# Pacing of the gpsimd gather stream: a wait on the chunk semaphores and a scratch memset after every sixth indirect DMA

A Trainium2 kernel in raw Bass, reviewed for correctness before it was run.

## The reference

~~~python
import numpy as np
import jax
import jax.numpy as jnp
def _softmax(x, axis=-1):
    return jax.nn.softmax(x, axis=axis)
def _gelu(x):
    return jax.nn.gelu(x, approximate=True)
def _silu(x):
    return jax.nn.silu(x)
def _sigmoid(x):
    return jax.nn.sigmoid(x)
def _layernorm(x, axis=-1, eps=1e-05):
    m = jnp.mean(x, axis=axis, keepdims=True)
    v = jnp.var(x, axis=axis, keepdims=True)
    return (x - m) / jnp.sqrt(v + eps)
def _scatter_add(tgt, idx, src, axis=0):
    return tgt.at[idx].add(src)
def _segment_sum(src, seg, n):
    return jax.ops.segment_sum(src, seg, n)
kernel_name = 'mk_dlrm_tower_d1_rec_r8_cec4bd'
def setup_inputs(seed: int=0):
    np.random.seed(seed)
    _w = jnp.asarray
    def _rec_inputs():
        import jax
        import jax.numpy as jnp
        _tk = jax.random.key(seed)
        dense_ctx = jax.random.normal(jax.random.fold_in(_tk, 190), (2048, 16), jnp.float32)
        ids = jnp.stack([jax.random.randint(jax.random.fold_in(_tk, 200 + f), (2048,), 0, v, jnp.int32) for f, v in enumerate([1000, 12500, 1000, 1000, 1250, 12500, 125000, 1000, 1250, 12500, 1000, 1000, 1250, 1000, 12500, 12500, 1000, 1000, 12500, 1000, 1000, 1000, 1000, 1000, 1000, 12500, 12500, 12500, 1000, 1000, 1000, 1000])], axis=1)
        tbl_0 = 0.05 * jax.random.normal(jax.random.fold_in(_tk, 500 + 0), (1000, 128), jnp.float32)
        tbl_1 = 0.05 * jax.random.normal(jax.random.fold_in(_tk, 500 + 1), (12500, 128), jnp.float32)
        tbl_2 = 0.05 * jax.random.normal(jax.random.fold_in(_tk, 500 + 2), (1000, 128), jnp.float32)
        tbl_3 = 0.05 * jax.random.normal(jax.random.fold_in(_tk, 500 + 3), (1000, 128), jnp.float32)
        tbl_4 = 0.05 * jax.random.normal(jax.random.fold_in(_tk, 500 + 4), (1250, 128), jnp.float32)
        tbl_5 = 0.05 * jax.random.normal(jax.random.fold_in(_tk, 500 + 5), (12500, 128), jnp.float32)
        tbl_6 = 0.05 * jax.random.normal(jax.random.fold_in(_tk, 500 + 6), (125000, 128), jnp.float32)
        tbl_7 = 0.05 * jax.random.normal(jax.random.fold_in(_tk, 500 + 7), (1000, 128), jnp.float32)
        tbl_8 = 0.05 * jax.random.normal(jax.random.fold_in(_tk, 500 + 8), (1250, 128), jnp.float32)
        tbl_9 = 0.05 * jax.random.normal(jax.random.fold_in(_tk, 500 + 9), (12500, 128), jnp.float32)
        tbl_10 = 0.05 * jax.random.normal(jax.random.fold_in(_tk, 500 + 10), (1000, 128), jnp.float32)
        tbl_11 = 0.05 * jax.random.normal(jax.random.fold_in(_tk, 500 + 11), (1000, 128), jnp.float32)
        tbl_12 = 0.05 * jax.random.normal(jax.random.fold_in(_tk, 500 + 12), (1250, 128), jnp.float32)
        tbl_13 = 0.05 * jax.random.normal(jax.random.fold_in(_tk, 500 + 13), (1000, 128), jnp.float32)
        tbl_14 = 0.05 * jax.random.normal(jax.random.fold_in(_tk, 500 + 14), (12500, 128), jnp.float32)
        tbl_15 = 0.05 * jax.random.normal(jax.random.fold_in(_tk, 500 + 15), (12500, 128), jnp.float32)
        tbl_16 = 0.05 * jax.random.normal(jax.random.fold_in(_tk, 500 + 16), (1000, 128), jnp.float32)
        tbl_17 = 0.05 * jax.random.normal(jax.random.fold_in(_tk, 500 + 17), (1000, 128), jnp.float32)
        tbl_18 = 0.05 * jax.random.normal(jax.random.fold_in(_tk, 500 + 18), (12500, 128), jnp.float32)
        tbl_19 = 0.05 * jax.random.normal(jax.random.fold_in(_tk, 500 + 19), (1000, 128), jnp.float32)
        tbl_20 = 0.05 * jax.random.normal(jax.random.fold_in(_tk, 500 + 20), (1000, 128), jnp.float32)
        tbl_21 = 0.05 * jax.random.normal(jax.random.fold_in(_tk, 500 + 21), (1000, 128), jnp.float32)
        tbl_22 = 0.05 * jax.random.normal(jax.random.fold_in(_tk, 500 + 22), (1000, 128), jnp.float32)
        tbl_23 = 0.05 * jax.random.normal(jax.random.fold_in(_tk, 500 + 23), (1000, 128), jnp.float32)
        tbl_24 = 0.05 * jax.random.normal(jax.random.fold_in(_tk, 500 + 24), (1000, 128), jnp.float32)
        tbl_25 = 0.05 * jax.random.normal(jax.random.fold_in(_tk, 500 + 25), (12500, 128), jnp.float32)
        tbl_26 = 0.05 * jax.random.normal(jax.random.fold_in(_tk, 500 + 26), (12500, 128), jnp.float32)
        tbl_27 = 0.05 * jax.random.normal(jax.random.fold_in(_tk, 500 + 27), (12500, 128), jnp.float32)
        tbl_28 = 0.05 * jax.random.normal(jax.random.fold_in(_tk, 500 + 28), (1000, 128), jnp.float32)
        tbl_29 = 0.05 * jax.random.normal(jax.random.fold_in(_tk, 500 + 29), (1000, 128), jnp.float32)
        tbl_30 = 0.05 * jax.random.normal(jax.random.fold_in(_tk, 500 + 30), (1000, 128), jnp.float32)
        tbl_31 = 0.05 * jax.random.normal(jax.random.fold_in(_tk, 500 + 31), (1000, 128), jnp.float32)
        _rk = jax.random.fold_in(_tk, 7)
        W_top1 = 0.0441942 * jax.random.normal(jax.random.fold_in(_tk, 801), (512, 512), jnp.float32)
        W_top2 = 0.0441942 * jax.random.normal(jax.random.fold_in(_tk, 802), (512, 256), jnp.float32)
        W_top3 = 0.0625 * jax.random.normal(jax.random.fold_in(_tk, 803), (256, 1), jnp.float32)
        b_top1 = jnp.zeros((512,), jnp.float32)
        b_top2 = jnp.zeros((256,), jnp.float32)
        return (dense_ctx, ids, tbl_0, tbl_1, tbl_2, tbl_3, tbl_4, tbl_5, tbl_6, tbl_7, tbl_8, tbl_9, tbl_10, tbl_11, tbl_12, tbl_13, tbl_14, tbl_15, tbl_16, tbl_17, tbl_18, tbl_19, tbl_20, tbl_21, tbl_22, tbl_23, tbl_24, tbl_25, tbl_26, tbl_27, tbl_28, tbl_29, tbl_30, tbl_31, W_top1, b_top1, W_top2, b_top2, W_top3)
    dense_ctx, ids, tbl_0, tbl_1, tbl_2, tbl_3, tbl_4, tbl_5, tbl_6, tbl_7, tbl_8, tbl_9, tbl_10, tbl_11, tbl_12, tbl_13, tbl_14, tbl_15, tbl_16, tbl_17, tbl_18, tbl_19, tbl_20, tbl_21, tbl_22, tbl_23, tbl_24, tbl_25, tbl_26, tbl_27, tbl_28, tbl_29, tbl_30, tbl_31, W_top1, b_top1, W_top2, b_top2, W_top3 = _rec_inputs()
    def _L0_rec_setup():
        import jax, jax.numpy as jnp
        import numpy as np
        B, F, D = (2048, 32, 128)
        key = jax.random.key(seed)
        inputs = jax.random.normal(key, (B, F, D), dtype=jnp.float32)
        return {'inputs': inputs}
    _L0_rec_all = _L0_rec_setup()
    _L0_rec_in = {k: v for k, v in _L0_rec_all.items() if k in ()}
    del _L0_rec_all
    return {'dense_ctx': dense_ctx, 'ids': ids, 'tbl_0': tbl_0, 'tbl_1': tbl_1, 'tbl_2': tbl_2, 'tbl_3': tbl_3, 'tbl_4': tbl_4, 'tbl_5': tbl_5, 'tbl_6': tbl_6, 'tbl_7': tbl_7, 'tbl_8': tbl_8, 'tbl_9': tbl_9, 'tbl_10': tbl_10, 'tbl_11': tbl_11, 'tbl_12': tbl_12, 'tbl_13': tbl_13, 'tbl_14': tbl_14, 'tbl_15': tbl_15, 'tbl_16': tbl_16, 'tbl_17': tbl_17, 'tbl_18': tbl_18, 'tbl_19': tbl_19, 'tbl_20': tbl_20, 'tbl_21': tbl_21, 'tbl_22': tbl_22, 'tbl_23': tbl_23, 'tbl_24': tbl_24, 'tbl_25': tbl_25, 'tbl_26': tbl_26, 'tbl_27': tbl_27, 'tbl_28': tbl_28, 'tbl_29': tbl_29, 'tbl_30': tbl_30, 'tbl_31': tbl_31, 'W_top1': W_top1, 'b_top1': b_top1, 'W_top2': W_top2, 'b_top2': b_top2, 'W_top3': W_top3}
def reference(dense_ctx, ids, tbl_0, tbl_1, tbl_2, tbl_3, tbl_4, tbl_5, tbl_6, tbl_7, tbl_8, tbl_9, tbl_10, tbl_11, tbl_12, tbl_13, tbl_14, tbl_15, tbl_16, tbl_17, tbl_18, tbl_19, tbl_20, tbl_21, tbl_22, tbl_23, tbl_24, tbl_25, tbl_26, tbl_27, tbl_28, tbl_29, tbl_30, tbl_31, W_top1, b_top1, W_top2, b_top2, W_top3):
    import jax
    import jax.numpy as jnp
    def _L0_rec_ref(inputs):
        import jax, jax.numpy as jnp
        import numpy as np
        B, F, D = (2048, 32, 128)
        dot_products = jnp.einsum('bfd,bgd->bfg', inputs, inputs)
        num_feas = inputs.shape[1]
        iu, ju = jnp.triu_indices(num_feas, k=1)
        return dot_products[:, iu, ju]
    e = jnp.stack([tbl_0[ids[:, 0]], tbl_1[ids[:, 1]], tbl_2[ids[:, 2]], tbl_3[ids[:, 3]], tbl_4[ids[:, 4]], tbl_5[ids[:, 5]], tbl_6[ids[:, 6]], tbl_7[ids[:, 7]], tbl_8[ids[:, 8]], tbl_9[ids[:, 9]], tbl_10[ids[:, 10]], tbl_11[ids[:, 11]], tbl_12[ids[:, 12]], tbl_13[ids[:, 13]], tbl_14[ids[:, 14]], tbl_15[ids[:, 15]], tbl_16[ids[:, 16]], tbl_17[ids[:, 17]], tbl_18[ids[:, 18]], tbl_19[ids[:, 19]], tbl_20[ids[:, 20]], tbl_21[ids[:, 21]], tbl_22[ids[:, 22]], tbl_23[ids[:, 23]], tbl_24[ids[:, 24]], tbl_25[ids[:, 25]], tbl_26[ids[:, 26]], tbl_27[ids[:, 27]], tbl_28[ids[:, 28]], tbl_29[ids[:, 29]], tbl_30[ids[:, 30]], tbl_31[ids[:, 31]]], axis=1)
    z = _L0_rec_ref(e)
    z = z.reshape(z.shape[0], -1)
    h = jnp.concatenate([z, dense_ctx], axis=1)
    h = jnp.maximum(h @ W_top1 + b_top1, 0.0)
    h = jnp.maximum(h @ W_top2 + b_top2, 0.0)
    y = h @ W_top3
    return y
_drawn_inputs = setup_inputs
def setup_inputs(seed=0):
    import zlib
    import numpy as np
    out = dict(_drawn_inputs(seed))
    spreads = {'b_top1': (0.0, 0.1), 'b_top2': (0.0, 0.1)}
    factors = {}
    for name, (base, spread) in spreads.items():
        noise = np.random.default_rng([zlib.crc32(name.encode()), seed]).standard_normal(out[name].shape)
        drawn = base * np.exp(spread * noise) if base else spread * noise
        out[name] = jnp.asarray(drawn.astype(out[name].dtype))
    for name, factor in factors.items():
        out[name] = (out[name] * factor).astype(out[name].dtype)
    return out
~~~

## The kernel before

This version passed the check below.

~~~python
from contextlib import ExitStack
import concourse.bass as bass
from concourse import mybir
F32 = mybir.dt.float32
F32R = mybir.dt.float32r
I32 = mybir.dt.int32
ALU = mybir.AluOpType
ACT = mybir.ActivationFunctionType
P = 128
N_FEAT = 32
N_DENSE = 16
HALF = N_FEAT // 2
N_SEL = 12
SEL_ROWS = 1000
SEL_K = 8
SEL_P = SEL_ROWS // SEL_K
SEL_P16 = SEL_P // 16 * 16
K_HALF = SEL_K // 2
N_GATH = N_FEAT - N_SEL
CHUNK = 4
CHUNKS = [(c, min(CHUNK, N_GATH - c)) for c in range(0, N_GATH, CHUNK)]
NC = len(CHUNKS)
PAIR = 2 * P
UNITS = N_SEL // 2
UNIT_SLOTS = 3
RAW_SLOTS = 4
def feature_slots(shapes):
    small = [f for f in range(N_FEAT) if shapes[f][0] == SEL_ROWS]
    selected = small[:N_SEL]
    return selected, [f for f in range(N_FEAT) if f not in selected]
def weight_rows(slots):
    def pair(a, b):
        i, j = sorted((slots[a], slots[b]))
        return i * N_FEAT - i * (i + 1) // 2 + j - i - 1
    n_pairs = N_FEAT * (N_FEAT - 1) // 2
    rows = []
    for g in [8 * k + e + 2 * j for k in range(2) for e in range(2) for j in range(4)]:
        for f in range(N_FEAT):
            h = f - HALF
            if f < HALF:
                rows.append(pair(f, g + HALF))
            elif h < g:
                rows.append(pair(f, g + HALF))
            elif h > g:
                rows.append(pair(g, h))
            else:
                rows.append(n_pairs + g)
    return rows
def dlrm_tower(nc, dense, ids, ids_selected, tables_selected, tables_gathered,
               w1, b1, w2, b2, w3, identity, row_numbers, upper_mask, out):
    n_samples = ids.shape[0]
    n_tiles = n_samples // P
    n_pairs = n_tiles // 2
    last = n_pairs - 1
    h1_n, h2_n = w2.shape
    K1, K2, K3 = w1.shape[0] // P, h1_n // P, h2_n // P
    assert n_pairs >= 3 and (K1, K2, K3) == (4, 4, 2) and NC == 5 and UNITS == 6 and n_pairs >= 4
    with ExitStack() as ctx:
        def sb(name, shape, dt=F32):
            return ctx.enter_context(nc.sbuf_tensor(name, shape, dt))
        def psum(name, shape, dt=F32):
            return ctx.enter_context(nc.psum_tensor(name, shape, dt))
        def sem(name):
            return ctx.enter_context(nc.semaphore(name))
        rows_T = sb("rows_T", [P, 2, P, N_FEAT])
        table_hi = sb("table_hi", [P, N_SEL, SEL_K, P], F32R)
        table_lo = sb("table_lo", [P, N_SEL, SEL_K, P], F32R)
        gathered = sb("gathered", [P, 2, N_GATH, P])
        onehot = sb("onehot", [P, 2, K_HALF, 2, PAIR], F32R)
        id_rows = sb("id_rows", [P, UNIT_SLOTS, 2, PAIR], I32)
        tile_ids = sb("tile_ids", [P, n_tiles, N_GATH], I32)
        dense_sb = sb("dense_sb", [P, n_tiles, 2, N_DENSE])
        ident = sb("ident", [P, P])
        row_no = sb("row_no", [P, SEL_K])
        dense_now = sb("dense_now", [P, 2, N_DENSE])
        upper = sb("upper", [P, HALF // 2, HALF], I32)
        diagonal = sb("diagonal", [P, HALF // 2, HALF])
        pairs = sb("pairs", [P, 2, 2, HALF, N_FEAT])
        w1_sb = sb("w1_sb", [P, K1, h1_n])
        w2_sb = sb("w2_sb", [P, K2, h2_n])
        w3_sb = sb("w3_sb", [P, K3])
        b1_sb = sb("b1_sb", [P, K2])
        b2_sb = sb("b2_sb", [P, K3])
        x0 = sb("x0", [P, K1, PAIR])
        x1 = sb("x1", [P, K2, PAIR])
        x2 = sb("x2", [P, K3, PAIR])
        y_sb = sb("y_sb", [1, PAIR])
        raw_slots = [pairs[:, 0, :, :, :].rearrange("p h g f -> p (h g f)"),
                     pairs[:, 1, :, :, :].rearrange("p h g f -> p (h g f)"),
                     x0[:, :, :].rearrange("p k s -> p (k s)"),
                     x1[:, :, :].rearrange("p k s -> p (k s)")]
        def raw(f):
            return raw_slots[f % RAW_SLOTS]
        sel_ps = psum("sel_ps", [P, 2, 2, PAIR])
        gram_ps = psum("gram_ps", [P, 4 * 16 * N_FEAT])
        work_ps = psum("work_ps", [P, 2, CHUNK, P])
        chunk_bank = [0, 1, 0, 0, 1, 1, 1, 1, 1, 1]
        pairs_bank = [1, 0]
        def layer_ps(bank, n):
            return work_ps[:, bank, 2 * n:2 * n + 2, :].rearrange("p a s -> p (a s)")
        def blocks():
            return gram_ps[:, :].rearrange("p (s q g e) -> p q g e s", q=4, g=HALF, e=2)
        row_no_in = sem("row_no_in")
        ident_in = sem("ident_in")
        consts_in = sem("consts_in")
        weights_in = sem("weights_in")
        table_in = [sem(f"table_in{f}") for f in range(N_SEL)]
        id_row_in = [sem(f"id_row_in{s}") for s in range(UNIT_SLOTS)]
        first_ids_in = sem("first_ids_in")
        tile_ids_in = sem("tile_ids_in")
        chunk_in = [[sem(f"chunk_in{b}_{c}") for c in range(NC)] for b in range(2)]
        hi_ready = sem("hi_ready")
        table_ready = sem("table_ready")
        onehot_ready = sem("onehot_ready")
        onehot_used = sem("onehot_used")
        sel_moved = sem("sel_moved")
        chunk_turned = sem("chunk_turned")
        chunk_moved = sem("chunk_moved")
        gram_done = sem("gram_done")
        gram_read = sem("gram_read")
        pairs_merged = sem("pairs_merged")
        pairs_ready = sem("pairs_ready")
        x0_done = sem("x0_done")
        x0_ready = sem("x0_ready")
        x1_done = sem("x1_done")
        x1_ready = sem("x1_ready")
        x2_done = sem("x2_done")
        x2_ready = sem("x2_ready")
        y_done = sem("y_done")
        y_ready = sem("y_ready")
        out_stored = sem("out_stored")
        def at(i, o, per_pair, more=0):
            return i * per_pair + (o * per_pair + more)
        def known_first(i, o):
            return isinstance(i, int) and i + o == 0
        block = ctx.enter_context(nc.Block())
        @block.sync
        def _(sp):
            def load_id_rows(i, o, u):
                slot = u % UNIT_SLOTS
                if u >= UNIT_SLOTS:
                    sp.wait_ge(onehot_ready, at(i, o, 2 * UNITS, 2 * (u - UNIT_SLOTS + 1)))
                elif not known_first(i, o):
                    sp.wait_ge(onehot_ready, at(i, o - 1, 2 * UNITS, 2 * (u + UNITS - UNIT_SLOTS + 1)))
                rows = ids_selected[2 * u:2 * u + 2, bass.ds(at(i, o, PAIR), PAIR)]
                sp.dma_start(id_rows[:, slot, :, :], rows.unsqueeze(0).broadcast_to([P, 2, PAIR])
                             ).then_inc(id_row_in[slot], 16)
            def load_table(f):
                if f >= RAW_SLOTS:
                    sp.wait_ge(table_ready, f - RAW_SLOTS + 1)
                sp.dma_start(raw(f)[0:SEL_P16, :], tables_selected[f, 0:SEL_P16, :]).then_inc(table_in[f], 16)
                sp.dma_start(raw(f)[SEL_P16:SEL_P, :], tables_selected[f, SEL_P16:SEL_P, :]
                             ).then_inc(table_in[f], 16)
            sp.dma_start(row_no[:, :], row_numbers).then_inc(row_no_in, 16)
            load_id_rows(0, 0, 0)
            load_table(0)
            load_table(1)
            load_id_rows(0, 0, 1)
            load_table(2)
            sp.dma_start(ident[:, :], identity).then_inc(ident_in, 16)
            load_table(3)
            for u in range(2, UNITS):
                load_id_rows(0, 0, u)
                load_table(2 * u)
                load_table(2 * u + 1)
            for q in range(4):
                for e in range(2):
                    part = slice(32 * q + 16 * e, 32 * q + 16 * e + 16)
                    sp.dma_start(upper[part, :, :], upper_mask[0:16, e::2, :]).then_inc(consts_in, 16)
                    sp.dma_start(diagonal[part, :, :], identity[e:HALF:2, 0:HALF].unsqueeze(0).broadcast_to(
                        [16, HALF // 2, HALF])).then_inc(consts_in, 16)
                    sp.dma_start(dense_sb[part, :, :, :].rearrange("s t h k -> s (t h) k"),
                                 dense.rearrange("(t s q) k -> q s t k", s=16, q=4)[q]).then_inc(consts_in, 16)
            for src, dst in ((w1.rearrange("(k p) n -> p k n", p=P), w1_sb[:, :, :]),
                             (w2.rearrange("(k p) n -> p k n", p=P), w2_sb[:, :, :]),
                             (w3, w3_sb[:, :]), (b1, b1_sb[:, :]), (b2, b2_sb[:, :])):
                sp.dma_start(dst, src).then_inc(weights_in, 16)
            with sp.Fori(0, n_pairs - 1) as i:
                for u in range(UNITS):
                    load_id_rows(i, 1, u)
            sp.wait_ge(out_stored, n_pairs * 16)
        @block.gpsimd
        def _(pool):
            for p in range(n_pairs):
                for t in range(2):
                    if p == 0 and t == 0:
                        pool.wait_ge(first_ids_in, 16)
                    elif p == 0:
                        pool.wait_ge(tile_ids_in, 16)
                    for c, (first, n) in enumerate(CHUNKS):
                        if p > 0:
                            pool.wait_ge(chunk_turned, 2 * NC * (p - 1) + NC * t + c + 1)
                        pool.nop(nofuse=True)
                        for g in range(first, first + n):
                            slot_id = tile_ids[:, 2 * p + t, g:g + 1]
                            nc.gpsimd.indirect_dma_start(
                                gathered[:, t, g, :], None, tables_gathered[g],
                                bass.IndirectOffsetOnAxis(ap=slot_id, axis=0)).then_inc(chunk_in[t][c], 16)
        @block.tensor
        def _(pe):
            def turn(i, o, cc):
                t, c = divmod(cc, NC)
                first, n = CHUNKS[c]
                pe.wait_ge(chunk_in[t][c], at(i, o, 16 * n, 16 * n))
                if cc == 1 and not known_first(i, o):
                    pe.wait_ge(sel_moved, at(i, o, UNITS, 1))
                elif cc == 4 and known_first(i, o):
                    pe.wait_ge(chunk_moved, 2)
                elif cc == 4:
                    pe.wait_ge(x0_ready, at(i, o - 1, 2, 1))
                elif cc >= 2:
                    pe.wait_ge(chunk_moved, at(i, o, 2 * NC, 1 if cc == 2 else cc))
                for g in range(n):
                    last_op = nc.tensor.transpose(work_ps[:, chunk_bank[cc], g, :], gathered[:, t, first + g, :],
                                                  ident[:, :])
                last_op.then_inc(chunk_turned, 1)
            def select(i, o, u):
                for h in range(2):
                    pe.wait_ge(onehot_ready, at(i, o, 2 * UNITS, 2 * u + h + 1))
                    if h == 0 and u >= 2:
                        pe.wait_ge(sel_moved, at(i, o, UNITS, u - 1))
                    elif h == 0 and not known_first(i, o):
                        pe.wait_ge(sel_moved, at(i, o - 1, UNITS, UNITS + u - 1))
                    for e in range(2):
                        for kk in range(K_HALF):
                            k = h * K_HALF + kk
                            for part in (table_hi, table_lo):
                                last_op = nc.tensor.matmul(sel_ps[:, u % 2, e, :], part[0:SEL_P, 2 * u + e, k, :],
                                                           onehot[0:SEL_P, h, kk, e, :],
                                                           start=(e == 0 and k == 0 and part is table_hi),
                                                           stop=(e == 1 and k == SEL_K - 1 and part is table_lo))
                    last_op.then_inc(onehot_used, 1)
            def gram(i, o, t, h):
                if h == 0:
                    pe.wait_ge(chunk_moved, at(i, o, 2 * NC, NC * (t + 1)))
                if t == 0 and h == 0:
                    pe.wait_ge(sel_moved, at(i, o, UNITS, UNITS))
                if not (known_first(i, o) and t == 0 and h == 0):
                    pe.wait_ge(gram_read, at(i, o, 4, 2 * t + h))
                for s in range(P // 8):
                    first = P // 2 * h + 4 * s
                    rows = rows_T[:, t, first:first + 4, :].rearrange("p a g -> p (a g)")
                    last_op = nc.tensor.matmul(gram_ps[:, P * s:P * s + P], rows, rows, start=True, stop=True)
                last_op.then_inc(gram_done, 1)
            def turn_pairs(i, o, t, bank):
                pe.wait_ge(pairs_ready, at(i, o, 2, t + 1))
                for k in range(2):
                    for h in range(2):
                        g = HALF // 2 + 4 * k
                        last_op = nc.tensor.transpose(
                            work_ps[:, bank, 2 * k + h, :],
                            pairs[:, t, h, g:g + 4, :].rearrange("p g f -> p (g f)"), ident[:, :])
                last_op.then_inc(x0_done, 1)
            def layer3(i, o):
                pe.wait_ge(x2_ready, at(i, o, 1, 1))
                for k in range(K3):
                    last_op = nc.tensor.matmul(layer_ps(1, 0)[0:1, :], w3_sb[:, k:k + 1], x2[:, k, :],
                                               start=(k == 0), stop=(k == K3 - 1))
                last_op.then_inc(y_done, 1)
            def layer1(i, o, m):
                for n in range(2):
                    for k in range(K1):
                        first = (2 * m + n) * P
                        last_op = nc.tensor.matmul(layer_ps(0, n), w1_sb[:, k, first:first + P],
                                                   x0[:, k, :], start=(k == 0), stop=(k == K1 - 1))
                last_op.then_inc(x1_done, 1)
            def layer2(i, o):
                pe.wait_ge(x1_ready, at(i, o, 2, 2))
                for n in range(K3):
                    for k in range(K2):
                        last_op = nc.tensor.matmul(layer_ps(0, n), w2_sb[:, k, n * P:(n + 1) * P],
                                                   x1[:, k, :], start=(k == 0), stop=(k == K2 - 1))
                last_op.then_inc(x2_done, 1)
            def to_first_gram(i, o):
                turn(i, o, 0)
                turn(i, o, 1)
                select(i, o, 2)
                turn(i, o, 2)
                pe.wait_ge(chunk_moved, at(i, o, 2 * NC, 2))
                turn_pairs(i, o - 1, 0, pairs_bank[0])
                select(i, o, 3)
                turn(i, o, 3)
                select(i, o, 4)
                turn(i, o, 4)
                pe.wait_ge(chunk_moved, at(i, o, 2 * NC, 4))
                turn_pairs(i, o - 1, 1, pairs_bank[1])
                select(i, o, 5)
                turn(i, o, 5)
                pe.wait_ge(x0_ready, at(i, o - 1, 2, 2))
                layer1(i, o - 1, 0)
                turn(i, o, 6)
                gram(i, o, 0, 0)
                turn(i, o, 7)
                pe.wait_ge(x1_ready, at(i, o - 1, 2, 1))
                layer1(i, o - 1, 1)
                gram(i, o, 0, 1)
                turn(i, o, 8)
            for u in range(UNITS):
                pe.wait_ge(table_ready, 2 * u + 2)
                select(0, 0, u)
                if u == 1:
                    pe.wait_ge(ident_in, 16)
                for cc in ((), (0,), (1, 2), (3, 4), (5,), (6, 7))[u]:
                    turn(0, 0, cc)
            turn(0, 0, 8)
            gram(0, 0, 0, 0)
            select(0, 1, 0)
            gram(0, 0, 0, 1)
            turn(0, 0, 9)
            gram(0, 0, 1, 0)
            select(0, 1, 1)
            gram(0, 0, 1, 1)
            pe.wait_ge(weights_in, 80)
            with pe.Fori(0, n_pairs - 2) as i:
                to_first_gram(i, 1)
                select(i, 2, 0)
                turn(i, 1, 9)
                layer2(i, 0)
                gram(i, 1, 1, 0)
                select(i, 2, 1)
                layer3(i, 0)
                gram(i, 1, 1, 1)
            def layer1_tile(t):
                for n in range(K2):
                    for k in range(K1):
                        last_op = nc.tensor.matmul(work_ps[:, t, n, :], w1_sb[:, k, n * P:(n + 1) * P],
                                                   x0[:, k, t * P:(t + 1) * P],
                                                   start=(k == 0), stop=(k == K1 - 1))
                last_op.then_inc(x1_done, 1)
            def layer2_tile(t):
                pe.wait_ge(x1_ready, 2 * last + t + 1)
                for n in range(K3):
                    for k in range(K2):
                        last_op = nc.tensor.matmul(work_ps[:, t, n, :], w2_sb[:, k, n * P:(n + 1) * P],
                                                   x1[:, k, t * P:(t + 1) * P],
                                                   start=(k == 0), stop=(k == K2 - 1))
                last_op.then_inc(x2_done, 1)
            def layer3_tile(t):
                pe.wait_ge(x2_ready, last + t + 1)
                for k in range(K3):
                    last_op = nc.tensor.matmul(work_ps[0:1, t, K3, :], w3_sb[:, k:k + 1],
                                               x2[:, k, t * P:(t + 1) * P],
                                               start=(k == 0), stop=(k == K3 - 1))
                last_op.then_inc(y_done, 1)
            to_first_gram(0, last)
            turn(0, last, 9)
            layer2(0, last - 1)
            gram(0, last, 1, 0)
            layer3(0, last - 1)
            turn_pairs(0, last, 0, 0)
            gram(0, last, 1, 1)
            pe.wait_ge(x0_ready, 2 * last + 1)
            layer1_tile(0)
            pe.wait_ge(y_ready, last)
            turn_pairs(0, last, 1, 1)
            pe.wait_ge(x0_ready, 2 * last + 2)
            layer1_tile(1)
            layer2_tile(0)
            layer2_tile(1)
            layer3_tile(0)
            layer3_tile(1)
        @block.scalar
        def _(act):
            def move_chunk(i, o, cc):
                t, c = divmod(cc, NC)
                first, n = CHUNKS[c]
                act.wait_ge(chunk_turned, at(i, o, 2 * NC, cc + 1))
                nc.scalar.activation(
                    rows_T[:, t, :, N_SEL + first:N_SEL + first + n],
                    work_ps[:, chunk_bank[cc], 0:n, :].rearrange("p f s -> p s f"), ACT.Copy).then_inc(chunk_moved, 1)
            def move_unit(i, o, u):
                if u == 0 and not known_first(i, o):
                    act.wait_ge(gram_done, at(i, o, 4))
                act.wait_ge(onehot_used, at(i, o, 2 * UNITS, 2 * u + 2))
                nc.scalar.activation(rows_T[:, :, :, 2 * u:2 * u + 2].rearrange("p t s e -> p (t s) e"),
                                     sel_ps[:, u % 2, :, :].rearrange("p e s -> p s e"), ACT.Copy
                                     ).then_inc(sel_moved, 1)
            def move_x0(i, o, t, bank):
                act.wait_ge(x0_done, at(i, o, 2, t + 1))
                for e in range(2):
                    last_op = nc.scalar.activation(
                        x0[:, e::2, t * P:(t + 1) * P].rearrange("p k (r s) -> p k r s", s=16),
                        work_ps[:, bank, :, :].rearrange("p (k h) (q e s) -> p k h q e s", k=2, q=4, e=2)[
                            :, :, :, :, e, :].rearrange("p k h q s -> p k (h q) s"), ACT.Copy)
                last_op.then_inc(x0_ready, 1)
            def move_x1(i, o, m):
                act.wait_ge(x1_done, at(i, o, 2, m + 1))
                for n in range(2 * m, 2 * m + 2):
                    last_op = nc.scalar.activation(x1[:, n, :], layer_ps(0, n % 2), ACT.Relu,
                                                   bias=b1_sb[:, n:n + 1])
                last_op.then_inc(x1_ready, 1)
            def move_x2(i, o):
                act.wait_ge(x2_done, at(i, o, 1, 1))
                for n in range(K3):
                    last_op = nc.scalar.activation(x2[:, n, :], layer_ps(0, n), ACT.Relu,
                                                   bias=b2_sb[:, n:n + 1])
                last_op.then_inc(x2_ready, 1)
            def move_y(i, o):
                act.wait_ge(y_done, at(i, o, 1, 1))
                if not known_first(i, o):
                    act.wait_ge(out_stored, at(i, o, 16))
                nc.scalar.activation(y_sb[:, :].rearrange("p (r s q) -> p r q s", q=4, s=16),
                                     layer_ps(1, 0)[0:1, :].rearrange("p (r q s) -> p r q s", q=4, s=16),
                                     ACT.Copy).then_inc(y_ready, 1)
                act.wait_ge(y_ready, at(i, o, 1, 1))
                act.dma_start(out[:, bass.ds(at(i, o, PAIR), PAIR)], y_sb[:, :]).then_inc(out_stored, 16)
            def step(i, o):
                move_chunk(i, o, 0)
                move_chunk(i, o, 1)
                move_unit(i, o, 2)
                move_chunk(i, o, 2)
                move_x0(i, o - 1, 0, pairs_bank[0])
                move_unit(i, o, 3)
                move_chunk(i, o, 3)
                move_unit(i, o, 4)
                move_chunk(i, o, 4)
                move_x0(i, o - 1, 1, pairs_bank[1])
                move_unit(i, o, 5)
                move_chunk(i, o, 5)
                move_x1(i, o - 1, 0)
                move_chunk(i, o, 6)
                move_chunk(i, o, 7)
                move_x1(i, o - 1, 1)
                move_chunk(i, o, 8)
                move_chunk(i, o, 9)
                move_x2(i, o - 1)
            def step_and_next(i, o):
                step(i, o)
                move_y(i, o - 1)
                move_unit(i, o + 1, 0)
                move_unit(i, o + 1, 1)
            act.dma_start(tile_ids[:, 0, :], ids[0:P, :]).then_inc(first_ids_in, 16)
            act.dma_start(tile_ids[:, 1:, :], ids[P:, :].rearrange("(t p) g -> p t g", p=P)
                          ).then_inc(tile_ids_in, 16)
            def split_table(f):
                act.wait_ge(table_in[f], 32)
                nc.scalar.activation(table_hi[0:SEL_P, f, :, :].rearrange("p k d -> p (k d)"),
                                     raw(f)[0:SEL_P, :], ACT.Copy).then_inc(hi_ready, 1)
            split_table(0)
            split_table(1)
            for u in range(UNITS):
                if u + 1 < UNITS:
                    split_table(2 * u + 2)
                    split_table(2 * u + 3)
                move_unit(0, 0, u)
                for cc in ((), (0,), (1, 2), (3, 4), (5,), (6, 7))[u]:
                    move_chunk(0, 0, cc)
            move_chunk(0, 0, 8)
            move_chunk(0, 0, 9)
            move_unit(0, 1, 0)
            move_unit(0, 1, 1)
            act.wait_ge(weights_in, 80)
            step_and_next(0, 1)
            with act.Fori(0, n_pairs - 3) as i:
                step_and_next(i, 2)
            step(0, last)
            def move_x1_tile(t):
                act.wait_ge(x1_done, 2 * last + t + 1)
                for n in range(K2):
                    last_op = nc.scalar.activation(x1[:, n, t * P:(t + 1) * P], work_ps[:, t, n, :],
                                                   ACT.Relu, bias=b1_sb[:, n:n + 1])
                last_op.then_inc(x1_ready, 1)
            def move_x2_tile(t):
                act.wait_ge(x2_done, last + t + 1)
                for n in range(K3):
                    last_op = nc.scalar.activation(x2[:, n, t * P:(t + 1) * P], work_ps[:, t, n, :],
                                                   ACT.Relu, bias=b2_sb[:, n:n + 1])
                last_op.then_inc(x2_ready, 1)
            def move_y_tile(t):
                act.wait_ge(y_done, last + t + 1)
                if t == 0:
                    act.wait_ge(out_stored, 16 * last)
                nc.scalar.activation(
                    y_sb[:, t * P:(t + 1) * P].rearrange("p (r s q) -> p r q s", q=4, s=16),
                    work_ps[0:1, t, K3, :].rearrange("p (r q s) -> p r q s", q=4, s=16), ACT.Copy
                ).then_inc(y_ready, 1)
            move_y(0, last - 1)
            move_x0(0, last, 0, 0)
            move_x0(0, last, 1, 1)
            move_x1_tile(0)
            move_x1_tile(1)
            move_x2_tile(0)
            move_x2_tile(1)
            move_y_tile(0)
            move_y_tile(1)
            act.wait_ge(y_ready, last + 2)
            act.dma_start(out[:, last * PAIR:n_samples], y_sb[:, :]).then_inc(out_stored, 16)
        @block.vector
        def _(dve):
            def compare(i, o, u):
                slot = u % UNIT_SLOTS
                dve.wait_ge(id_row_in[slot], at(i, o, 16 * UNITS // UNIT_SLOTS, 16 * (u // UNIT_SLOTS + 1)))
                for h in range(2):
                    if not (known_first(i, o) and u == 0):
                        dve.wait_ge(onehot_used, at(i, o, 2 * UNITS, 2 * u + h - 1))
                    for kk in range(K_HALF):
                        k = h * K_HALF + kk
                        last_op = nc.vector.tensor_scalar(onehot[:, h, kk, :, :].rearrange("p e s -> p (e s)"),
                                                          id_rows[:, slot, :, :].rearrange("p e s -> p (e s)"),
                                                          row_no[:, k:k + 1], None, ALU.is_equal)
                    last_op.then_inc(onehot_ready, 1)
            def turn_gram(i, o, t, h):
                dve.wait_ge(gram_done, at(i, o, 4, 2 * t + h + 1))
                for q in range(4):
                    quadrant = slice(32 * q, 32 * q + 32)
                    last_op = nc.vector.transpose(pairs[quadrant, t, h, :, :], blocks()[quadrant, q, :, :, :])
                last_op.then_inc(gram_read, 1)
            def merge_pairs(i, o, t):
                dve.wait_ge(gram_read, at(i, o, 4, 2 * t + 2))
                dve.nop(nofuse=True)
                nc.vector.tensor_copy(dense_now[:, :, :].rearrange("p h k -> p (h k)"),
                                      dense_sb[:, bass.ds(at(i, o, 2, t), 1), :, :].rearrange("p t h k -> p (t h k)"))
                lower_half = pairs[:, t, :, HALF // 2:, HALF:]
                nc.vector.copy_predicated(lower_half, upper[:, :, :].unsqueeze(1).broadcast_to([P, 2, HALF // 2, HALF]),
                                          pairs[:, t, :, 0:HALF // 2, 0:HALF]).then_inc(pairs_merged, 1)
                dve.wait_ge(pairs_merged, at(i, o, 2, t + 1))
                dve.nop(nofuse=True)
                nc.vector.copy_predicated(
                    lower_half,
                    diagonal[:, :, :].bitcast(I32).unsqueeze(1).broadcast_to([P, 2, HALF // 2, HALF]),
                    dense_now[:, :, :].unsqueeze(2).broadcast_to([P, 2, HALF // 2, HALF])).then_inc(pairs_ready, 1)
            def split_table(f):
                dve.wait_ge(hi_ready, f + 1)
                nc.vector.tensor_tensor(table_lo[0:SEL_P, f, :, :].rearrange("p k d -> p (k d)"),
                                        raw(f)[0:SEL_P, :],
                                        table_hi[0:SEL_P, f, :, :].rearrange("p k d -> p (k d)").bitcast(F32),
                                        ALU.subtract).then_inc(table_ready, 1)
            def to_first_gram(i, o):
                turn_gram(i, o - 1, 1, 1)
                compare(i, o, 3)
                merge_pairs(i, o - 1, 1)
                compare(i, o, 4)
                compare(i, o, 5)
            def grams_and_next(i, o):
                compare(i, o + 1, 0)
                turn_gram(i, o, 0, 0)
                turn_gram(i, o, 0, 1)
                merge_pairs(i, o, 0)
                compare(i, o + 1, 1)
                turn_gram(i, o, 1, 0)
                compare(i, o + 1, 2)
            dve.wait_ge(row_no_in, 16)
            compare(0, 0, 0)
            split_table(0)
            split_table(1)
            for u in range(1, UNITS):
                split_table(2 * u)
                split_table(2 * u + 1)
                compare(0, 0, u)
            dve.wait_ge(consts_in, 384)
            grams_and_next(0, 0)
            with dve.Fori(0, n_pairs - 2) as i:
                to_first_gram(i, 1)
                grams_and_next(i, 1)
            to_first_gram(0, last)
            turn_gram(0, last, 0, 0)
            turn_gram(0, last, 0, 1)
            merge_pairs(0, last, 0)
            turn_gram(0, last, 1, 0)
            turn_gram(0, last, 1, 1)
            merge_pairs(0, last, 1)
def kernel(**inputs):
    import numpy as np
    import concourse.bacc as bacc
    from concourse.bass_utils import run_bass_kernel_spmd
    tables = [np.asarray(inputs[f"tbl_{f}"]) for f in range(N_FEAT)]
    selected, gathered = feature_slots([t.shape for t in tables])
    ids = np.asarray(inputs["ids"])
    arrays = {
        "dense": np.asarray(inputs["dense_ctx"]),
        "ids": ids[:, gathered],
        "ids_selected": ids[:, selected].T,
        "tables_selected": np.stack([tables[f].reshape(SEL_P, SEL_K * P) for f in selected]),
        **{f"table_{f}": tables[f] for f in gathered},
        "w1": np.asarray(inputs["W_top1"])[weight_rows(selected + gathered)],
        "b1": np.asarray(inputs["b_top1"]).reshape(-1, P).T,
        "w2": np.asarray(inputs["W_top2"]),
        "b2": np.asarray(inputs["b_top2"]).reshape(-1, P).T,
        "w3": np.asarray(inputs["W_top3"]).reshape(-1, P).T,
        "identity": np.eye(P, dtype=np.float32),
        "row_numbers": np.arange(P * SEL_K, dtype=np.float32).reshape(P, SEL_K),
        "upper_mask": np.tile(np.triu(np.ones((HALF, HALF), np.int32), 1), (P, 1, 1)),
    }
    arrays = {name: np.ascontiguousarray(a) for name, a in arrays.items()}
    nc = bacc.Bacc("TRN2", target_bir_lowering=False, num_devices=1)
    dram = {name: nc.dram_tensor(name, a.shape, mybir.dt.from_np(a.dtype), kind="ExternalInput").ap()
            for name, a in arrays.items()}
    n_samples = ids.shape[0]
    out = nc.dram_tensor("out", (1, n_samples), F32, kind="ExternalOutput").ap()
    dlrm_tower(nc, dram["dense"], dram["ids"], dram["ids_selected"], dram["tables_selected"],
               [dram[f"table_{f}"] for f in gathered], dram["w1"], dram["b1"], dram["w2"], dram["b2"],
               dram["w3"], dram["identity"], dram["row_numbers"], dram["upper_mask"], out)
    result = run_bass_kernel_spmd(nc, [arrays], core_ids=[0])
    return result.results[0]["out"].reshape(n_samples, 1)
~~~

## The change

The change paces the indirect gathers of every pair after the first. A running count is kept, and at every sixth gather that is not the first of its chunk, gpsimd waits until the chunk's earlier gathers have landed. It then writes zeros to a small scratch tile before issuing more. One gather stays in flight across the pause, so the DMA engines keep some work while bursts of descriptors are spread out; the results are meant to stay unchanged.

~~~diff
--- before.py
+++ after.py
@@ -21,8 +21,9 @@
 CHUNKS = [(c, min(CHUNK, N_GATH - c)) for c in range(0, N_GATH, CHUNK)]
 NC = len(CHUNKS)
 PAIR = 2 * P
 UNITS = N_SEL // 2
+BURST = 6
 UNIT_SLOTS = 3
 RAW_SLOTS = 4
 def feature_slots(shapes):
     small = [f for f in range(N_FEAT) if shapes[f][0] == SEL_ROWS]
@@ -84,8 +85,9 @@
         x0 = sb("x0", [P, K1, PAIR])
         x1 = sb("x1", [P, K2, PAIR])
         x2 = sb("x2", [P, K3, PAIR])
         y_sb = sb("y_sb", [1, PAIR])
+        idle = sb("idle", [P, 256])
         raw_slots = [pairs[:, 0, :, :, :].rearrange("p h g f -> p (h g f)"),
                      pairs[:, 1, :, :, :].rearrange("p h g f -> p (h g f)"),
                      x0[:, :, :].rearrange("p k s -> p (k s)"),
                      x1[:, :, :].rearrange("p k s -> p (k s)")]
@@ -180,8 +182,9 @@
                     load_id_rows(i, 1, u)
             sp.wait_ge(out_stored, n_pairs * 16)
         @block.gpsimd
         def _(pool):
+            issued = 0
             for p in range(n_pairs):
                 for t in range(2):
                     if p == 0 and t == 0:
                         pool.wait_ge(first_ids_in, 16)
@@ -195,8 +198,13 @@
                             slot_id = tile_ids[:, 2 * p + t, g:g + 1]
                             nc.gpsimd.indirect_dma_start(
                                 gathered[:, t, g, :], None, tables_gathered[g],
                                 bass.IndirectOffsetOnAxis(ap=slot_id, axis=0)).then_inc(chunk_in[t][c], 16)
+                            issued += 1
+                            if p > 0 and issued % BURST == 0 and g > first:
+                                pool.wait_ge(chunk_in[t][c], 16 * n * p + 16 * (g - first))
+                                pool.nop(nofuse=True)
+                                nc.gpsimd.memset(idle[:, :], 0.0)
         @block.tensor
         def _(pe):
             def turn(i, o, cc):
                 t, c = divmod(cc, NC)
~~~

## The check

The check is the build for the chip, then a run in the instruction-level simulator with its race detector on. The run must end, and the outputs must be finite and agree with the reference within bounds. The ways it can end:

A. it passes
B. a data race: two accesses to the same memory (SBUF, PSUM or DRAM) that nothing orders, a PSUM bank conflict among them
C. a semaphore race: a wait that different increments can meet, or an increment or clear that is not ordered with a wait and can change what the wait sees
D. deadlock or hang: instructions wait on each other for ever, whether the build finds the cycle, the simulator stops, or the run times out
E. NaN or inf turns up in an output or on the way
F. wrong values: finite, but they differ from the reference by more than the check allows
G. a read of memory that was never written or still holds another tile's data, or an access out of bounds
H. the build refuses the kernel: no space, an operand or instruction that the hardware rules do not allow, or a check of the builder such as low-precision accumulation
I. the chip stops the program with an error

## The review, before the run

The diff touches the gpsimd block, one new SBUF tensor, and the ten `chunk_in[t][c]` semaphores. PE, ACT, DVE and SP are unchanged.

**Where the new code runs.** Each half-pair issues 20 gathers in five chunks of `n = 4`, so each pair issues 40. With `p > 0`, the first hit is `issued = 42`. Chunks begin at `issued % 4 == 1`, and a multiple of six is even, so a hit is always the second or fourth gather of its chunk. `g - first` is therefore 1 or 3, and `g > first` never excludes a hit.

**Deadlock.** At `p = 1`, `issued = 42`, the wait is `16 * 4 * 1 + 16 * 1 = 80`. Six gathers have been issued on that semaphore by then, worth 96. For `g - first = 3` the wait is 64p + 48 against 64p + 64 issued. The target is always reachable from DMAs already issued, none of which needs gpsimd to move on. No cycle arises.

**Base value of the semaphore.** `pool.wait_ge(chunk_turned, 2 * NC * (p - 1) + NC * t + c + 1)` precedes each chunk. PE increments `chunk_turned` only after its own wait for the previous pair's full total. The semaphore therefore stands at exactly 64p when the chunk starts, and earlier pairs cannot disturb the new wait.

**Which increments meet the new wait.** This is the weak place. At `issued = 42` two gathers, g = 0 and g = 1 of chunk (0, 0), are in flight together. Both carry `.then_inc(chunk_in[t][c], 16)`, and the wait asks for 64 + 16.

Either gather can supply those 16, or a mixture of both can, since each DMA's completion is posted by up to 16 engines that finish independently. The Trainium skill's DMA page states that a partial count with two DMAs sharing one semaphore says nothing about which has landed, and that one queue does not order their completions. With `g - first = 3` there are four DMAs in flight and a wait for three of them.

Every earlier wait avoids this. `chunk_in` is awaited by PE at `16 * n`, the whole chunk. `consts_in` is awaited at 384 = 24 × 16, `weights_in` at 80 = 5 × 16, and `table_in[f]` at 32 for its two loads. `first_ids_in` and `tile_ids_in` are separate although both loads leave ACT one after the other. `id_row_in[slot]` has one load in flight, because `load_id_rows` first waits on `onehot_ready`. The new wait is the only one at an intermediate count with another increment outstanding.

No data depends on this wait, since gpsimd reads nothing from `gathered`. The numbers would stay right, but a detector that asks whether a wait has a determined set of increments has reason to refuse it.

**`idle`.** Only gpsimd writes it and nobody reads it. Successive memsets are same-engine writes to the same partitions with no explicit semaphore. The second comes at `issued = 48`, after the first doubtful wait at 42, so a complaint here would come later.

**Space.** Per partition, `rows_T` takes 32768 bytes, the two tables 98304, `gathered` 20480 and `onehot` 16384. Everything before the change sums to about 210880. `idle` adds 1024, giving about 211904 plus small padding. About 208 KiB is usable, which is 212992, so it fits with roughly 1 KiB to spare.

**Other points found safe.** The memset is fp32 in SBUF, so gpsimd does not touch PSUM. The gathers still follow `chunk_turned`, so WAR on `gathered` is unchanged. PE still waits for the full chunk. Shapes, indices and numerics do not change, and every read of `gathered` still follows its load.

The least trust belongs to `pool.wait_ge(chunk_in[t][c], 16 * n * p + 16 * (g - first))`. The remaining doubt is whether the detector treats gathers from one gpsimd queue as ordered. If it does, this wait has a determined set of increments.

Chances: A 25%, B 5%, C 61%, D 2%, E 0.5%, F 1%, G 0.5%, H 4%, I 1%.

Forecast: C

## The result

The version failed with a semaphore race.

~~~text
SemaphoreRace: Pool (I-327) waits for semaphore $121 chunk_in0_0 >= 80, which can be met by Pool (I-322) (incremented it to 80) and also by Pool (I-325) (incremented it to 96): on hardware the wait may pass after either.
~~~

## The repair

A later version passed the same check. Against the failing version:

~~~diff
--- before.py
+++ after.py
@@ -22,7 +22,6 @@
 NC = len(CHUNKS)
 PAIR = 2 * P
 UNITS = N_SEL // 2
-BURST = 6
 UNIT_SLOTS = 3
 RAW_SLOTS = 4
 def feature_slots(shapes):
@@ -86,7 +85,6 @@
         x1 = sb("x1", [P, K2, PAIR])
         x2 = sb("x2", [P, K3, PAIR])
         y_sb = sb("y_sb", [1, PAIR])
-        idle = sb("idle", [P, 256])
         raw_slots = [pairs[:, 0, :, :, :].rearrange("p h g f -> p (h g f)"),
                      pairs[:, 1, :, :, :].rearrange("p h g f -> p (h g f)"),
                      x0[:, :, :].rearrange("p k s -> p (k s)"),
@@ -183,7 +181,6 @@
             sp.wait_ge(out_stored, n_pairs * 16)
         @block.gpsimd
         def _(pool):
-            issued = 0
             for p in range(n_pairs):
                 for t in range(2):
                     if p == 0 and t == 0:
@@ -199,11 +196,10 @@
                             nc.gpsimd.indirect_dma_start(
                                 gathered[:, t, g, :], None, tables_gathered[g],
                                 bass.IndirectOffsetOnAxis(ap=slot_id, axis=0)).then_inc(chunk_in[t][c], 16)
-                            issued += 1
-                            if p > 0 and issued % BURST == 0 and g > first:
-                                pool.wait_ge(chunk_in[t][c], 16 * n * p + 16 * (g - first))
+                            if p > 0 and g == first and (t, c) != (0, 0):
+                                bt, bc = divmod(NC * t + c - 1, NC)
+                                pool.wait_ge(chunk_in[bt][bc], 16 * CHUNKS[bc][1] * (p + 1))
                                 pool.nop(nofuse=True)
-                                nc.gpsimd.memset(idle[:, :], 0.0)
         @block.tensor
         def _(pe):
             def turn(i, o, cc):
~~~

## Which parts matter

Each of these was run through the same check:

- only the part of the repair at lines 202 to 206 (from `issued += 1`) of the failing version: passed the check

## Why

The fault is the wait added inside the gather loop of the gpsimd block, `pool.wait_ge(chunk_in[t][c], 16 * n * p + 16 * (g - first))`. It asks for a partial count on a semaphore while more increments to it are already outstanding than the count requires.

Pair 0 issues 40 gathers and skips the wait because of `p > 0`. In pair 1 the first gather of chunk (0, 0) makes `issued` 41, and the second makes it 42. Now `issued % BURST == 0` holds, and so does `g > first`, since g is 1 and first is 0. The target is 16 * 4 * 1 + 16 * 1 = 80.

At the start of that chunk the semaphore stands at 64. `chunk_turned` held gpsimd back until PE had turned the same chunk of pair 0, and PE had itself waited for 64. Two gathers are then in flight, each with `.then_inc(chunk_in[t][c], 16)`, and together they take the semaphore to 96.

In the simulated run one increment brought it to 80 and the other to 96. Nothing orders the two completions, so either can be the one that meets 80. The message says this: `>= 80, which can be met by Pool (I-322) (incremented it to 80) and also by Pool (I-325) (incremented it to 96)`. Only p = 1 with `g - first` = 1 gives 80 on `chunk_in0_0`, so the trip is certain.

Later hits have the same form. At `issued` = 48 the target is 64 + 48 = 112, with 128 already issued on that semaphore.

The part of the repair that starts at `issued += 1` passed the check alone. In it the wait moves to the preceding chunk: `bt, bc = divmod(NC * t + c - 1, NC)` and `16 * CHUNKS[bc][1] * (p + 1)`. All four of that chunk's gathers for pair p have been issued by then. The next gathers on that semaphore belong to pair p + 1 and follow this wait in gpsimd's order. The count can be reached only when all four have landed.

This removes the ambiguity and is not merely a way to quiet the checker. The gather just issued signals a different semaphore, so it can still stay in flight across the pause.

The guard `(t, c) != (0, 0)` is needed by the code's arithmetic. Without it, `divmod(-1, NC)` gives (-1, 4), which indexes the last chunk of the second half. gpsimd would wait there for gathers of pair p that stand later in its own stream (not run).

Deleting `BURST`, the `idle` tensor and `issued = 0` has nothing to do with the failure. The partial run kept all three and passed, which also shows that `idle` fits in SBUF.

The passing part also drops the memset and changes how often the pause occurs. No run keeps `nc.gpsimd.memset(idle[:, :], 0.0)` beside an unambiguous wait. The evidence therefore does not settle whether successive memsets would have drawn a complaint of their own.

## On a chip

On a chip the wait could pass with a mixture of partial completions from the gathers in flight, as the Trainium skill's page "DMA: Bandwidth & Descriptors" describes for DMAs that share a semaphore. By the code no value would change: gpsimd then clears `idle`, which nobody reads, and issues further gathers that `chunk_turned` already guards, and PE still waits for the whole chunk, so only the pacing would be looser than written. No run on a chip is shown.

## The review in hindsight

The review named the wait, the trip and the number before the run: `issued = 42`, target 80, 96 issued. The deciding step was to go on after showing that the target can be reached and ask "Which increments meet the new wait." It then compared the line with older waits on DMA semaphores and found it to be "the only one at an intermediate count with another increment outstanding."

It also kept apart two questions that are easily merged. It noted that "No data depends on this wait" and still forecast a refusal, because the detector judges the wait rather than the data behind it.

Its remaining doubt was whether gathers from one gpsimd queue count as ordered. The message answered that for these two gathers: they do not. Its space sum of about 211904 bytes with `idle` agrees with the partial run, which kept that tensor and built.

## What to carry to other kernels

When a change adds a wait on a DMA semaphore, write down the count already issued on it at that point as well as the count waited for. If more has been issued than the wait asks for, and a DMA that it counts may still be in flight together with one beyond its count, several of them can meet it, and sharing one issuing queue does not order them. Wait for the full total of a closed group of DMAs, and let any DMA that should stay in flight signal another semaphore. This holds even for a wait used only for pacing, with no data behind it.
